# A change to a kernel

A Trainium2 kernel in raw Bass. Each change is traced through the code before it is run; then its result is given, and at the end why.

## The inputs

The reference program's inputs, by name, type and shape:

~~~text
L0_attn_x: float32 [1, 2048, 128]
L0_attn_Wq: float32 [128, 128]
L0_attn_bq: float32 [128]
L0_attn_Wk: float32 [128, 128]
L0_attn_bk: float32 [128]
L0_attn_Wv: float32 [128, 128]
L0_attn_bv: float32 [128]
L0_attn_Wo: float32 [128, 128]
L0_attn_bo: float32 [128]
L0_ffn_router_w: float32 [16, 128]
L0_ffn_gate_up_proj: float32 [16, 128, 256]
L0_ffn_down_proj: float32 [16, 128, 128]
L0_ffn_shared_gate_w: float32 [512, 128]
L0_ffn_shared_up_w: float32 [512, 128]
L0_ffn_shared_down_w: float32 [128, 512]
L0_c: float32 [1, 128]
L0_wmod: float32 [128, 768]
L1_attn_Wk: float32 [128, 16]
L1_attn_Wv: float32 [128, 16]
L1_attn_Wq: float32 [8, 128, 16]
L1_attn_Wp: float32 [128, 128]
L1_attn_bp: float32 [128]
L1_ffn_W_r: float32 [128, 128]
L1_ffn_W_k: float32 [128, 128]
L1_ffn_W_v: float32 [128, 128]
L1_ffn_mu_r: float32 [128]
L1_ffn_mu_k: float32 [128]
L1_c: float32 [1, 128]
L1_wmod: float32 [128, 768]
~~~

## The kernel

This version passes the check below. Parts that the changes do not touch are left out, as marked.

~~~python
import concourse.bass as bass
from concourse import mybir
from contextlib import ExitStack
F32 = mybir.dt.float32
BF16 = mybir.dt.bfloat16
ALU = mybir.AluOpType
ACT = mybir.ActivationFunctionType
AX = mybir.AxisListType
S = 2048
NC_ = 4
CH = 512
EPS = 1e-5
NEG = -1e30
LEAD = 5
NT = 31
PW = 129
U32 = mybir.dt.uint32
I32 = mybir.dt.int32
def adaln_two_layers(nc, A, out):
    ctx = ExitStack()
    with ctx:
# ... lines 22 to 26 left out
        sems, counts = {}, {}
        def sem(name):
            if name not in sems:
                sems[name] = ctx.enter_context(nc.semaphore(name))
                counts[name] = 0
            return sems[name]
        def add(eng, fn, sig=None, after=(), by=1):
            tok = None
            if sig is not None:
                sem(sig)
                counts[sig] += by
                tok = (sig, counts[sig])
            queues[eng].append((fn, sig, by, [t for t in after if t is not None]))
            return tok
        def dma(dst, src, sig, after=(), eng="sp"):
# ... lines 42 to 52 left out
        Qs = sb("Qs", [128, 16, 2 * CH], BF16)
        Q1 = Qs[:, :, :].rearrange("p h n -> p (h n)").rearrange("p (h n) -> p h n", h=8)
        Ks = sb("Ks", [128, 8, S], BF16)
        Va = sb("Va", [128, 16, 16, 32])
        V1 = sb("V1", [128, 16, 32])
        xs = sb("xs", [128, 16, 128])
        hT = sb("hT", [128, 1 + S])
        xh = sb("xh", [128, 8, 128])
        PT = [sb(f"PT{i}", [128, 1024]) for i in range(4)]
# ... lines 62 to 68 left out
        Os = sb("Os", [128, 2, CH])
        rl = sb("rl", [128, 16, 16])
        vw = sb("vw", [128, 2, 4, 128])
        vwT = sb("vwT", [128, 2, CH])
# ... lines 73 to 87 left out
        XP = sb("XP", [128, 16, PW])
        OH = sb("OH", [128, 16, 16])
        OHb = sb("OHb", [128, 16, 16], BF16)
        Ub = sb("Ub", [128, 128], BF16)
        onesb = sb("onesb", [128, 128], BF16)
        LT = sb("LT", [128, 16, 16])
        iti = sb("iti", [128, 33], I32)
        itf = sb("itf", [128, 33])
# ... lines 96 to 98 left out
        sgT, suT = sb("sgT", [128, CH]), sb("suT", [128, CH])
        sdT = sb("sdT", [128, 4, 128])
# ... lines 101 to 104 left out
        mur, muk, omr, omk = (sb(n, [128, 1]) for n in ("mur", "muk", "omr", "omk"))
        desc = sb("desc", [128, 16])
# ... lines 107 to 115 left out
        lg, eq, wv_ = (rt[:, 4 * i:4 * i + 4, :] for i in range(3))
        lm = sb("lm", [128, 16])
        wm = sb("wm", [128, 4])
        At = [pb("At0", [128, 1024]), pb("At1", [128, 1024])]
        Sb = [pb("Sb0", [128, CH]), pb("Sb1", [128, CH])]
        Ob = pb("Ob", [128, CH])
        Mb = pb("Mb", [128, CH])
# ... lines 123 to 130 left out
        lx = [dma(xs[:, 0:4, :], xd[:, 0:4, :], "ld_x0")]
# ... lines 132 to 142 left out
        dma(wm_sb[0][:, 256:768], A["L0_wmod"][:, 256:768], "ld_wm")
        lw = dma(wm_sb[1][:, 0:768], A["L1_wmod"], "ld_wm")
        def load_rest():
            for dst, src in ((woT[:, :], A["L0_attn_Wo"]),
                             (boB[:, :], A["L0_attn_bo"].partition_broadcast(128)),
                             (bpB[:, :], A["L1_attn_bp"].partition_broadcast(128)),
                             (rwT[:, :], A["L0_ffn_router_w"]),
                             (sgT[:, :], A["L0_ffn_shared_gate_w"]), (suT[:, :], A["L0_ffn_shared_up_w"]),
                             (sdT[:, :, :], A["L0_ffn_shared_down_w"].rearrange("(b f) h -> f b h", f=128)),
                             (wk1[:, :], A["L1_attn_Wk"]), (wv1[:, :], A["L1_attn_Wv"]),
                             (wq1[:, :], A["L1_attn_Wq"].rearrange("c d q -> c (d q)")),
                             (wp1[:, :], A["L1_attn_Wp"]),
                             (wr[:, :], A["L1_ffn_W_r"]), (wkk[:, :], A["L1_ffn_W_k"]), (wvv[:, :], A["L1_ffn_W_v"]),
                             (mur[:, :], col(A["L1_ffn_mu_r"])), (muk[:, :], col(A["L1_ffn_mu_k"]))):
                t = dma(dst, src, "ld_w1")
            return t
        free = {k: None for k in ("M", "O", "S0", "S1", "A0", "A1")}
        t_mh = add("po", lambda e: e.memset(mh[:, :], -0.5), "c1")
        c0 = add("po", lambda e: e.memset(idf[:, :], 0.0), "c0")
        t_id = add("po", lambda e: e.affine_select(out=idf[:, :], in_=idf[:, :], compare_op=ALU.not_equal, fill=1.0,
                                                   base=0, pattern=[[-1, 128]], channel_multiplier=1), "c1", [c0])
        t_one = add("po", lambda e: e.memset(hT[:, 0:1], 0.0), "c1")
        c2 = add("dv", lambda e: e.memset(onesf[:, :], 1.0), "c2")
        t_qz = [add("dv", lambda e: e.memset(Qs[:, :, 0:CH].bitcast(F32), 0.0), "c2")]
        t_va = [add("po", lambda e: e.memset(Va[:, 0:4, :, :], 1.0), "c4")]
        def more_constants():
            add("po", lambda e: e.memset(mq[:, :], 0.0), "c0")
            c0 = add("po", lambda e: e.memset(mk[:, :], 0.0), "c0")
            add("po", lambda e: e.affine_select(out=mq[:, :], in_=mq[:, :], compare_op=ALU.is_ge, fill=NEG,
                                                base=0, pattern=[[-1, 128]], channel_multiplier=1), "c1", [c0])
            add("po", lambda e: e.affine_select(out=mk[:, :], in_=mk[:, :], compare_op=ALU.is_ge, fill=NEG,
                                                base=0, pattern=[[1, 128]], channel_multiplier=-1), "c1")
            add("po", lambda e: e.iota(iti[:, 0:32], [[1, 32]], base=0, channel_multiplier=0), "c5")
            add("po", lambda e: e.iota(iti[:, 32:33], [[1, 1]], base=0, channel_multiplier=1), "c5")
            add("po", lambda e: e.memset(Ub[:, :], 1.0), "c5")
            add("po", lambda e: e.memset(onesb[:, :], 1.0), "c5")
            c5 = add("po", lambda e: e.memset(XP[:, 0, :], 0.0), "c5")
# ... lines 180 to 193 stand in the diff
            return add("dv", lambda e: e.tensor_tensor(cs[:, :], cc[:, :], csg[:, :], ALU.mult), "dv_set", [t, lc])
        def mod_columns(items, ready):
            for i, k in items:
                j = (0, 1, 3, 4)[k]
                tm = add("pe", lambda e, i=i, j=j, k=k: e.matmul(Mb[:, 4 * i + k:4 * i + k + 1],
                         wm_sb[i][:, 128 * j:128 * j + 128], cs[:, i:i + 1], start=True, stop=True),
                         "pe_set", [ready, tcs, free["M"]])
            for i in range(2):
# ... lines 202 to 205 left out
                t = add("dv", lambda e, i=i, o=o, ks=ks: e.tensor_copy(mc[:, i, ks[0]:ks[-1] + 1], Mb[:, o:o + len(ks)]), "dv_set", [tm])
                t = add("dv", lambda e, i=i, ks=ks: e.tensor_scalar(mc[:, i, ks[0] + 1:ks[-1] + 1:2], mc[:, i, ks[0] + 1:ks[-1] + 1:2],
                                                                    1.0, None, ALU.add), "dv_set", [t])
                free["M"] = t
                for k in ks:
                    tmc[i, k] = t
        def gates():
            for i in range(2):
                t = add("dv", lambda e, i=i: e.tensor_scalar(cb[:, i, :], onesf[:, :], cs[:, i:i + 1], None, ALU.mult),
                        "dv_set", [tcs, c2])
            for i in range(2):
                for k, j in enumerate((2, 5)):
                    g = 2 * i + k
                    tm = add("pe", lambda e, i=i, j=j, g=g: e.matmul(Mb[:, 128 * g:128 * g + 128],
                             cb[:, i, :], wm_sb[i][:, 128 * j:128 * j + 128], start=True, stop=True), "pe_set", [t, lw, free["M"]])
            Mv = Mb[:, :].rearrange("p (g n) -> p g n", g=4)
            add("dv", lambda e: e.tensor_scalar(gt[:, 0, :, :], Mv, 0.0, 2.0, ALU.is_ge, ALU.mult), "dv_set", [tm])
            gf = gB[:, :, :].rearrange("p g n -> p (g n)")
            t2 = add("dv", lambda e: e.tensor_copy(gf, Mb[:, :]), "dv_set")
            free["M"] = t2
            t2 = add("dv", lambda e: e.scalar_tensor_tensor(PT[2][:, CH:], gf, -1.0, gf, ALU.mult, ALU.max), "dv_set", [t2])
            t2 = add("dv", lambda e: e.tensor_scalar(PT[2][:, CH:], PT[2][:, CH:], 0.25, None, ALU.max), "dv_set", [t2])
            return add("dv", lambda e: e.scalar_tensor_tensor(gf, PT[2][:, 0:CH], -1.0, PT[2][:, CH:], ALU.add, ALU.mult), "dv_set", [t2])
        def scale_w(w, g):
            return add("po", lambda e: e.tensor_tensor(w[:, :], w[:, :], gB[:, g, :], ALU.mult), "po_set", [tg, l1])
        xh_tok = [None, None]
        ln_tok = {}
        def ln_a(c, x_ready, xt=None):
            own = xt is None
            xh_free = xh_tok[c % 2] if own else t_zx
            if xt is None:
                xt = lambda t: xh[:, t % 8, :]
            for t_ in range(4 * c, 4 * c + 4):
                a = add("dv", lambda e, t_=t_: e.bn_stats(st[:, t_, :], xs[:, t_, :]), "dv_ln", [x_ready])
            for t_ in range(4 * c, 4 * c + 4):
                a = add("dv", lambda e, t_=t_: e.bn_aggr(mv[:, t_, :], st[:, t_, :]), "dv_ln", [a])
            cs_ = slice(4 * c, 4 * c + 4)
            b = add("po", lambda e: e.tensor_scalar(ve[:, cs_], mv[:, cs_, 1], EPS, None, ALU.add), "po_ln", [a])
            b = add("po", lambda e: e.tensor_tensor(rs[:, cs_], ve[:, cs_], mh[:, :], ALU.pow), "po_ln", [b, t_mh])
            ln_tok[c] = (b, xh_free, xt, own)
        def ln_n(c):
            b, xh_free, xt, own = ln_tok[c]
            for t_ in range(4 * c, 4 * c + 4):
                d = add("dv", lambda e, t_=t_: e.tensor_scalar(xt(t_), xs[:, t_, :], mv[:, t_, 0:1], rs[:, t_:t_ + 1],
                                                               ALU.subtract, ALU.mult), "dv_xh", [b, xh_free])
            ln_tok[c] = (d, xt, own)
        def ln_b(c, layer, second, bank, bkey, hT_free):
            d, xt, own = ln_tok[c]
            k = 2 if second else 0
            for j in range(4):
                p = add("pe", lambda e, j=j: e.transpose(bank[:, 128 * j:128 * j + 128], xt(4 * c + j), idf[:, :]),
                        "pe_ln", [d, free[bkey], t_id])
            f = add("ac", lambda e: e.activation(hT[:, 1 + CH * c:1 + CH * c + CH], bank, ACT.Identity,
# ... lines 259 to 264 left out
        def hc(c, a=0, b=CH):
            return hT[:, 1 + CH * c + a:1 + CH * c + b]
        split_state = {"n": 0, "wr": [[], []]}
        def split(bank, bkey, ready, rows, bias, scale, place, sub="po"):
            n = split_state["n"]
            split_state["n"] += 1
            s = n % 2
            prev = split_state["wr"][s]
            f = qf[0:rows, s, :]
            if bias is None:
                a = add("ac", lambda e: e.activation(f, bank[0:rows, :], ACT.Copy, scale=scale), "ac_sp", [ready] + prev)
            else:
                a = add("ac", lambda e: e.activation(f, bank[0:rows, :], ACT.Identity, bias=bias, scale=scale), "ac_sp",
                        [ready, tbq] + prev)
            free[bkey] = a
# ... lines 280 to 286 stand in the diff
        RUNS = {"q": ((0, 3, 0), (3, 2, 1), (5, 1, 2)), "k": ((0, 3, 0), (3, 2, 0), (5, 1, 0))}
        def store_rows(kind, scr, parts, sig, tok):
            rows, _, n = parts.shape
            for j, k, p0 in RUNS[kind]:
                src = parts[:, p0:p0 + k, :] if kind == "k" else parts[:, p0:p0 + 1, :].to_broadcast([rows, k, n])
                t = dma(scr[j:j + k].rearrange("s p n -> p s n"), src, sig, [tok])
            return t
        t_q, t_k, t_v, hts = [], [], [], []
        def slab0(which, c, parts, tok):
            cols = slice(CH * c, CH * c + CH) if which == "k" else slice(CH * (c % 2), CH * (c % 2) + CH)
            scr = scratch[which][:, :, CH * c:CH * c + CH]
            tw = store_rows(which, scr, parts, f"sw{which}{c}", tok)
            for par in range(2):
                slab = Ks[48 * par:48 * par + 48, :, cols] if which == "k" else Qs[48 * par:48 * par + 48, par:16:2, cols]
# ... lines 301 to 304 left out
        def project_k(c, bank, key):
            p = add("pe", lambda e: e.matmul(bank[:, :], wkT[:, :], hc(c), start=True, stop=True), "pe_pr", [hts[c][0], free[key], l0])
            t_k.append(split(bank, key, p, 128, bk[:, :], 1.0, lambda parts, g: slab0("k", c, parts, g), "dv")[1])
        def project_q(c, bank=Mb, key="M", sub="po"):
            p = add("pe", lambda e: e.matmul(bank[:, :], wqT[:, :], hc(c), start=True, stop=True), "pe_pr", [hts[c][0], free[key], l0])
            t_q.append(split(bank, key, p, 128, bqs[:, :], 8.0 ** -0.5, lambda parts, g: slab0("q", c, parts, g), sub)[1])
        def project_v(c):
            for j in range(4):
                p = add("pe", lambda e, j=j: e.matmul(Ob[:, 128 * j:128 * j + 128], hc(c, 128 * j, 128 * j + 128), wvT[:, :],
                                                      start=True, stop=True), "pe_pr", [free["O"], hts[c][0], lv])
            for j in range(4):
                t = add("dv", lambda e, j=j: e.tensor_tensor(
                    Va[:, 4 * c + j, :, 0:8], Ob[:, 128 * j:128 * j + 128].rearrange("p (h d) -> p h d", d=8),
                    bvB[:, :].rearrange("p (h d) -> p h d", d=8), ALU.add), "dv_v", [p, t_va[c], lv])
            free["O"] = t
            t_v.append(t)
        def turn0(c):
            hts.append(ln_b(c, 0, False, At[c % 2][:, 0:CH], f"A{c % 2}", None))
        def output_bias0(c):
            return add("po", lambda e: e.tensor_tensor(xs[:, 4 * c:4 * c + 4, :], xs[:, 4 * c:4 * c + 4, :],
                       boB[:, :].unsqueeze(1).to_broadcast([128, 4, 128]), ALU.add), "po_xb", [hts[c][1], t_dn])
        def attention(L, units, smm, stmm, vmm, width, dcols, d_ready, shift_dst, wout, t_wout, x_ready, s_ready, st_ready,
                      before=(), hooks=(), on_chunk=None):
# ... lines 328 to 337 left out
            def at(step, fn):
                later.setdefault(step, []).append(fn)
# ... lines 340 to 351 left out
                free[f"S{b}"] = add("dv", lambda e: e.tensor_reduce(mx[:, u, 4 * qt + h4, kb:kb + 1], Sb[b][:, 0:n], AX.X, ALU.max),
                               f"at_mx", [p])
# ... lines 354 to 356 left out
                    a = add("dv", lambda e: e.tensor_reduce(nm[:, u, :], mx[:, u, :, 0:nk], AX.X, ALU.max, negate=True),
                            f"at_nm", [free[f"S{b}"]])
# ... lines 359 to 361 left out
                    a = add("po", lambda e: e.tensor_copy(z[:, :, 0], nv), f"at_n3", [a])
                    a = add("po", lambda e: e.tensor_tensor(rv, nv, z[:, :, 0], ALU.subtract), f"at_n3", [a])
                    a = add("po", lambda e: e.tensor_copy(z[:, :, 1], rv), f"at_n3", [a])
                    t_n3 = add("po", lambda e: e.tensor_tensor(z[:, :, 2], rv, z[:, :, 1], ALU.subtract), f"at_n3", [a])
# ... lines 366 to 393 left out
            def emit_pv(j, pair):
# ... lines 395 to 399 left out
                for i in range(2):
                    g = 2 * pair + i
                    p = add("pe", lambda e, g=g, i=i: e.matmul(Ob[32 * g:32 * g + 32, lo:CH], vmm(u, kt, g),
                            PT[slot][:, CH * i + lo:CH * i + CH], start=(kt == 0), stop=True,
                            skip_group_check=(kt > 0), tile_position=(0, 32 * g)), f"at_pv", [ex_tok[(j, pair)], free["O"], d_ready(u, kt)])
# ... lines 405 to 407 left out
            def finish(u, j, p):
# ... lines 409 to 413 left out
                def turn():
# ... lines 415 to 422 left out
                        w = add("dv", lambda e, qt=qt: e.tensor_tensor(
                            vw[:, c % 2, qt, 4 * dcols * quad:4 * dcols * quad + 4 * dcols].rearrange("p (g d) -> p g d", d=dcols),
                            Mq[:, 4 * qt:4 * qt + 4, 0:dcols],
                            rl[:, u, 4 * qt:4 * qt + 4].unsqueeze(2).to_broadcast([128, 4, dcols]), ALU.mult),
                            f"at_vw", [r, vw_tok[c % 2]])
                    free["M"] = w
                    if quad == nq - 1:
# ... lines 430 to 438 left out
                        def project(a):
# ... lines 440 to 444 left out
                            xv = xs[:, 4 * c:4 * c + 4, :]
                            x = add("dv", lambda e: e.tensor_tensor(xv, xv, Mb[:, :].rearrange("p (t n) -> p t n", t=4), ALU.add),
                                    f"at_x", [p, ("po_xb", counts["po_xb"])])
# ... lines 448 to 454 left out
            now = [-2]
# ... lines 456 to 494 left out
            while later:
                now[0] += 1
# ... lines 497 to 504 left out
        def s0(u, _):
# ... lines 506 to 508 left out
            for qt, kb in order:
                for h4 in range(4):
                    hd = 4 * quad + h4
                    q0 = CH * (c % 2) + 128 * qt
                    r.append((qt, h4, kb, [((0, CH), Qs[0:96, hd, q0:q0 + 128], Ks[0:96, hd // 2, CH * kb:CH * kb + CH], True, True)]))
            return r
        def st0(u, kt, pair):
            c, quad = units0[u]
            q0 = CH * (c % 2)
            return 0, [((CH * i, CH * i + CH), Ks[0:99, (4 * quad + 2 * pair + i) // 2, 128 * kt:128 * kt + 128],
                        Qs[0:99, 4 * quad + 2 * pair + i, q0:q0 + CH], True, True) for i in range(2)]
        def sh0(u, h4):
            c, quad = units0[u]
            return Qs[96:99, 4 * quad + h4, CH * (c % 2):CH * (c % 2) + CH]
        R = {}
        def route(c, bank, key):
            ts = slice(4 * c, 4 * c + 4)
            R[c] = ln_b(c, 0, True, bank[:, :], key, hts[c][0])
            for j in range(4):
                p = add("pe", lambda e, j=j: e.matmul(bank[:, 16 * j:16 * j + 16], hc(c, 128 * j, 128 * j + 128), rwT[:, :],
                                                      start=True, stop=True), "ff_lg", [R[c][0], free[key], l1])
            a = add("dv", lambda e: e.tensor_copy(lg, bank[:, 0:64].rearrange("p (t n) -> p t n", t=4)), "ff_r", [p])
            free[key] = a
# ... lines 532 to 538 stand in the diff
        def next_q(c, x, p, at, now):
            if c + 2 < 4:
# ... lines 541 to 604 stand in the diff
        for t in range(15):
# ... lines 606 to 613 stand in the diff
            v = Kf[:, K0:K0 + n]
            K0 += n
            return v
        cmp_ = kv(256).rearrange("p (n k) -> p n k", n=16)
        tot, til, sta, end, s128 = (kv(16) for _ in range(5))
        post = kv(256).rearrange("p (t n) -> p t n", t=16)
# ... lines 620 to 627 stand in the diff
        a = add("dv", lambda e: e.tensor_reduce(sta, cmp_, AX.X, ALU.add), "ff_p", [a])
        add("dv", lambda e: e.tensor_tensor(end, sta, til, ALU.add), "ff_p", [a])
        a = add("dv", lambda e: e.tensor_scalar(s128, sta, 128.0, None, ALU.mult), "ff_p")
        t_end = a
        a = add("dv", lambda e: e.tensor_tensor(post, Mb[:, 0:256].rearrange("p (t n) -> p t n", t=16), sq(s128.unsqueeze(1)),
                                                ALU.add), "ff_p", [a])
        free["M"] = a
        a = add("dv", lambda e: e.tensor_tensor(post, post, OH[:, :, :], ALU.mult), "ff_p", [a])
        a = add("dv", lambda e: e.tensor_reduce(posf, post, AX.X, ALU.add), "ff_p", [a])
        t_pos = add("dv", lambda e: e.tensor_copy(posu[:, :], posf), "ff_p", [a])
        t_sc = add("ac", lambda e: e.activation(XP[:, :, 128], lm[:, :], ACT.Sigmoid), "ff_sc", [R["oh"], t_zx])
        a = add("dv", lambda e: e.tensor_tensor(cm2, end.unsqueeze(1).to_broadcast([128, NT, 16]),
                                                itf[:, 0:NT].unsqueeze(2).to_broadcast([128, NT, 16]), ALU.is_le), "ff_p", [t_end])
        a = add("dv", lambda e: e.tensor_reduce(ef, cm2, AX.X, ALU.add), "ff_p", [a])
        a = add("dv", lambda e: e.tensor_scalar(ef, ef, 15.0, 128.0, ALU.min, ALU.mult), "ff_p", [a])
        a = add("dv", lambda e: e.tensor_scalar(ef, ef, itf[:, 32:33], None, ALU.add), "ff_p", [a])
        t_idx = add("dv", lambda e: e.tensor_copy(idxu[:, :], ef), "ff_p", [a])
        off = lambda v: bass.IndirectOffsetOnAxis(ap=v, axis=0)
        for t in range(16):
# ... lines 647 to 654 stand in the diff
        wall = A["L0_ffn_experts"]
        wtok, wfree = {}, {}
        def fetch_w(i):
            wtok[i] = add("po", lambda e: e.indirect_dma_start(out=Wt[i % NW], out_offset=None, in_=wall,
                          in_offset=off(idxu[:, i:i + 1])), f"wt{i % NW}", [t_idx, pv0, wfree.get(i - NW)], by=16)
        for i in range(NW):
            fetch_w(i)
        xtok = {}
        for b_ in range(0, NT, 4):
            e_ = min(b_ + 4, NT)
# ... lines 665 to 706 stand in the diff
        hs_t, gu_t, a_t, at_t, rf = {}, {}, {}, {}, {}
        def st_t1(i):
            k = i % 2
            p = add("pe", lambda e: e.transpose(banks["t1"][k], XS[:, i, 0:128], idf[:, :]), "m_t1", [xtok[i], bf["t1"][k]])
            bf["t1"][k] = hs_t[i] = add("ac", lambda e: e.activation(hS[i % 4], banks["t1"][k], ACT.Identity,
                bias=mc[:, 0, 2:3], scale=mc[:, 0, 3:4]), "m_h", [p, gu_t.get(i - 4), pv0])
        def st_gu(i):
            k = i % 2
            gu_t[i] = p = add("pe", lambda e: e.matmul(banks["gu"][k], hS[i % 4], Wt[i % NW][:, 0:256], start=True, stop=True),
                              "m_gu", [hs_t[i], wtok[i], bf["gu"][k]])
            G, U, sc = banks["gu"][k][:, 0:128], banks["gu"][k][:, 128:256], XS[:, i, 128:129]
            a = add("ac", lambda e: e.activation(sgS[i % 4], G, ACT.Sigmoid, scale=sc), "m_sg", [p, rf.get((i - 4, "sg"))])
            b = add("dv", lambda e: e.scalar_tensor_tensor(sgS[i % 4], G, sc, sgS[i % 4], ALU.mult, ALU.mult), "m_d", [a])
            d = add("dv", lambda e: e.scalar_tensor_tensor(acS[i % 4], U, sc, sgS[i % 4], ALU.mult, ALU.mult), "m_d",
# ... lines 721 to 723 left out
        def st_t2(i):
# ... lines 725 to 728 left out
        def st_y(i):
            k = i % 2
            p = add("pe", lambda e: e.matmul(banks["y"][k], aT[i % 4], Wt[i % NW][:, 256:384], start=True, stop=True), "m_y",
                    [at_t[i], bf["y"][k]])
            rf[i, "y"] = wfree[i] = p
            y = add("dv", lambda e: e.tensor_tensor(YS[:, i, :], banks["y"][k], gB[:, 1, :], ALU.mult), "m_ys", [p])
            bf["y"][k] = y
            if i % 4 == 3 or i == NT - 1:
                b_ = i // 4 * 4
# ... lines 738 to 752 stand in the diff
                        in_offset=off(posu[:, t:t + 1])), f"yg{c}", [R["yd"], t_sx], by=16)
            xv = xs[:, 4 * c:4 * c + 4, :]
            xd1[c] = add("dv", lambda e, xv=xv, c=c: e.tensor_tensor(xv, xv, XP[:, 4 * c:4 * c + 4, 0:128], ALU.add), "ff_x", [g])
        F = {"down": hfree}
        t_q1, t_kk, t_v1s, h1 = [], [], [], []
        def setup1n(c):
            ln_a(c, xd1[c])
            ln_n(c)
        def setup1a(c, bank, key):
# ... lines 762 to 768 stand in the diff
                scr = scratch["k1"][:, :, cols]
                tw = store_rows("k", scr, parts, f"k1w{c}", g)
                return [tw, dma(Ks[0:96, 7, cols], scr.rearrange("j d n -> (j d) n"), f"k1{c}", [tw, pv0])]
            def place_q(parts, g):
                scr = scratch["q1"][:, :, cols]
# ... lines 774 to 787 stand in the diff
        def s1(u, _):
            c, quad = units1[u]
            r = []
            for qt in range(4):
                for kb in range(c + 1):
                    for h4 in range(4):
                        qap = Q1[0:96, 4 * quad + h4, CH * c + 128 * qt:CH * c + 128 * qt + 128]
                        n = CH if kb < c else 128 * (qt + 1)
                        m = [((0, n), qap, Ks[0:96, 7, CH * kb:CH * kb + n], True, True)]
                        if kb == c:
                            m.append(((n - 128, n), idb[:, :], mq[:, :], False, True))
                        r.append((qt, h4, kb, m))
            return r
        def st1(u, kt, pair):
# ... lines 802 to 805 left out
            for i in range(2):
                hd = 4 * quad + 2 * pair + i
                r.append(((CH * i + lo, CH * i + CH), Ks[0:99, 7, 128 * kt:128 * kt + 128],
                          Q1[0:99, hd, CH * c + lo:CH * c + CH], True, True))
                if diag:
                    r.append(((CH * i + lo, CH * i + lo + 128), idb[:, :], mk[:, :], False, True))
# ... lines 812 to 818 left out
        mt = Vf[:, 3072:3072 + 10 * CH].rearrange("p (a n) -> p a n", n=CH)
        def mix_start(c, x, p, at, now):
            s = 5 * (c % 2)
            xr, xk, kr, sr, vv = (mt[:, s + i, :] for i in range(5))
            hp = hT[:, CH * c:CH * c + CH]
            old = mixed.get(c - 2)
            def a0():
                mixed[c, "h"] = ln_b(c, 1, True, Mb[:, :], "M", h1[c][0])
# ... lines 827 to 833 stand in the diff
                mixed[c, "xk"] = d
                mixed[c, "d"] = d2
            def a1b():
                p = add("pe", lambda e: e.matmul(Mb[:, :], wkk[:, :], xk, start=True, stop=True), "cm_p", [mixed[c, "xk"], free["M"]])
                a = add("dv", lambda e: e.tensor_scalar(kr, Mb[:, :], 0.0, None, ALU.max), "cm_d", [p])
                free["M"] = a
                mixed[c, "k"] = add("dv", lambda e: e.tensor_tensor(kr, kr, kr, ALU.mult), "cm_d", [a])
            def a2():
                for j in range(4):
                    p = add("pe", lambda e, j=j: e.matmul(Mb[:, 128 * j:128 * j + 128], xr[:, 128 * j:128 * j + 128], wr[:, :],
                                                          start=True, stop=True), "cm_p", [mixed[c, "d"], free["M"]])
                free["M"] = mixed[c, "s"] = add("ac", lambda e: e.activation(sr, Mb[:, :], ACT.Sigmoid), "cm_a", [p])
            def a3():
                for j in range(4):
                    p = add("pe", lambda e, j=j: e.matmul(Mb[:, 128 * j:128 * j + 128], kr[:, 128 * j:128 * j + 128], wvv[:, :],
                                                          start=True, stop=True), "cm_p", [mixed[c, "k"], free["M"], t_wvv])
                a = add("dv", lambda e: e.tensor_tensor(vv, sr, Mb[:, :], ALU.mult), "cm_d", [p, mixed[c, "s"]])
                free["M"] = a
                mixed[c] = a
                xv = xs[:, 4 * c:4 * c + 4, :]
                a = add("dv", lambda e: e.tensor_tensor(xv, xv, vv.rearrange("p (t n) -> p t n", t=4), ALU.add), "cm_d",
                        [a, mixed[c, "h"][1]])
                mixed["out"] = dma(out.rearrange("a (t p) n -> p (a t) n", p=128)[:, 4 * c:4 * c + 4, :], xv, "st_out", [a])
            for k, fn in ((1, lambda: ln_a(c, x)), (4, lambda: ln_n(c)), (6, a0), (7, a1), (9, a1b), (10, a2), (12, a3)):
                at(now + k, fn)
        attention(1, units1, s1, st1, lambda u, kt, g: V1[:, kt, :], width1, 16, lambda u, kt: t_v1s[kt // 4],
                  lambda u, h4: Q1[96:99, 4 * units1[u][1] + h4, CH * units1[u][0]:CH * units1[u][0] + CH],
# ... lines 861 to 870 stand in the diff
        block = ctx.enter_context(nc.Block())
        @block.sync
        def _(e):
            tail = queues["sp"].pop()
            run("sp", e)
            for s, v in tail[3]:
                e.wait_ge(sems[s], v)
# ... lines 878 to 884 left out
        def _(e):
            run("ac", e)
        @block.gpsimd
        def _(e):
            run("po", e)
_TURNED = ('L0_attn_Wq', 'L0_attn_Wk', 'L0_attn_Wv', 'L0_attn_Wo', 'L0_ffn_router_w', 'L0_ffn_shared_gate_w',
           'L0_ffn_shared_up_w', 'L0_ffn_shared_down_w', 'L1_ffn_W_r', 'L1_ffn_W_k', 'L1_ffn_W_v')
def kernel(**inputs):
# ... lines 893 to 899 left out
    given['L0_ffn_experts'] = _np.concatenate([given.pop('L0_ffn_gate_up_proj').reshape(2048, 256),
                                               given.pop('L0_ffn_down_proj').reshape(2048, 128)], axis=1)
# ... lines 902 to 914 left out
~~~

## The check

Each version is built for the chip and then run in the instruction-level simulator with its race detector on. The run must end, and the outputs must be finite and agree with the reference within bounds. A version can fail by a data race, a semaphore race, a deadlock, NaN or inf, wrong values, a read of memory that it has not written, or a refusal by the build. The simulator fills memory that was never written with NaN and refuses most reads of bytes that still belong to an earlier tile.

## Change 1, to the kernel above

~~~diff
--- before.py
+++ after.py
@@ -180,14 +180,18 @@
             t_ub = add("po", lambda e: e.affine_select(out=Ub[:, :], in_=Ub[:, :], compare_op=ALU.is_gt, fill=0.0,
                                                        base=0, pattern=[[1, 128]], channel_multiplier=-1), "c5", [c5])
             t_zx = dma(sorted_x.rearrange("(i p) n -> p i n", p=128), XP[:, 0:1, :].to_broadcast([128, NT, PW]), "zx", [c5], eng="po")
+            return t_ub, t_zx
+        def late_constants():
             t_v1 = add("dv", lambda e: e.memset(V1[:, :, :], 1.0), "c2")
             for n in range(16):
-                add("dv", lambda e, n=n: e.memset(desc[:, n:n + 1], float(16 - n)), "c2")
+                t_de = add("dv", lambda e, n=n: e.memset(desc[:, n:n + 1], float(16 - n)), "c2")
             t_it = add("dv", lambda e: e.tensor_copy(itf[:, :], iti[:, :]), "dv_it", [t_ub])
             add("dv", lambda e: e.tensor_scalar(k128[:, :], itf[:, 0:16], 128.0, None, ALU.mult), "dv_it", [t_it])
-            add("dv", lambda e: e.tensor_tensor(LT[:, :, :], itf[:, 0:16].unsqueeze(2).to_broadcast([128, 16, 16]),
-                                                itf[:, 0:16].unsqueeze(1).to_broadcast([128, 16, 16]), ALU.is_gt), "dv_it", [t_it])
-            return t_ub, t_zx, t_v1
+            t_it = add("dv", lambda e: e.tensor_tensor(LT[:, :, :], itf[:, 0:16].unsqueeze(2).to_broadcast([128, 16, 16]),
+                                                       itf[:, 0:16].unsqueeze(1).to_broadcast([128, 16, 16]), ALU.is_gt), "dv_it", [t_it])
+            add("dv", lambda e: e.tensor_scalar(omr[:, :], mur[:, :], -1.0, 1.0, ALU.mult, ALU.add), "dv_om", [l1])
+            t_om = add("dv", lambda e: e.tensor_scalar(omk[:, :], muk[:, :], -1.0, 1.0, ALU.mult, ALU.add), "dv_om")
+            R.update(v1=t_v1, desc=t_de, it=t_it, om=t_om)
         tmc = {}
         def mod_silu():
             t = add("ac", lambda e: e.activation(csg[:, :], cc[:, :], ACT.Sigmoid), "ac_set", [lc])
@@ -280,7 +284,7 @@
             p = [q3[0:rows, s, i, :] for i in range(3)]
             b = add("ac", lambda e: e.activation(p[0], f, ACT.Copy), "ac_sp", [a])
             r = add(sub, lambda e: e.tensor_tensor(f, f, p[0], ALU.subtract), sub + "_sp", [b])
-            d = add("dv", lambda e: e.tensor_copy(p[1], f), "dv_sp", [r])
+            d = add(sub, lambda e: e.tensor_copy(p[1], f), sub + "_sp", [r])
             g = add(sub, lambda e: e.tensor_tensor(p[2], f, p[1], ALU.subtract), sub + "_sp", [d])
             split_state["wr"][s] = place(q3[0:rows, s, :, :], g)
             return split_state["wr"][s]
@@ -532,7 +536,7 @@
             b4 = lambda v: v.to_broadcast([128, 4, 16])
             a = add("dv", lambda e: e.tensor_reduce(lm[:, ts], lg, AX.X, ALU.max), "ff_r", [a])
             a = add("dv", lambda e: e.tensor_tensor(eq, lg, b4(lm[:, ts].unsqueeze(2)), ALU.is_equal), "ff_r", [a])
-            a = add("dv", lambda e: e.tensor_tensor(wv_, eq, b4(desc[:, :].unsqueeze(1)), ALU.mult), "ff_r", [a])
+            a = add("dv", lambda e: e.tensor_tensor(wv_, eq, b4(desc[:, :].unsqueeze(1)), ALU.mult), "ff_r", [a, R["desc"]])
             a = add("dv", lambda e: e.tensor_reduce(wm[:, :], wv_, AX.X, ALU.max), "ff_r", [a])
             a = add("dv", lambda e: e.tensor_tensor(OH[:, ts, :], wv_, b4(wm[:, :].unsqueeze(2)), ALU.is_equal), "ff_r", [a])
             R["oh"] = add("dv", lambda e: e.tensor_copy(OHb[:, ts, :], OH[:, ts, :]), "ff_r", [a])
@@ -541,64 +545,101 @@
                 q_free[c + 2] = [p]
                 at(now + 1, lambda: project_q(c + 2))
             if c < 3:
-                at(now + 1, lambda: ln_a(c, x, lambda t: XP[:, t, 0:128]))
-                at(now + 4, lambda: ln_n(c))
-                at(now + 6, lambda: route(c, Mb, "M"))
+                at(now + 3, lambda: ln_a(c, x, lambda t: XP[:, t, 0:128]))
+                at(now + 6, lambda: ln_n(c))
+                at(now + 8, lambda: route(c, Mb, "M"))
+        ams = [PT[2][:, 0:CH], PT[2][:, CH:], PT[3][:, 0:CH], PT[3][:, CH:]]
+        bsg, bt = (PT[i][:, :].rearrange("p (k n) -> p k n", k=2) for i in range(2))
+        am_free, bt_tok, bsg_tok = [None] * 4, [None, None], [None, None]
+        hfree, xd1, pend = {}, {}, []
+        def shared_up(c, bl):
+            k, s = bl % 2, bl % 4
+            pvs = ("at_pv", counts["at_pv"])
+            G, U = At[k][:, 0:CH], At[k][:, CH:]
+            for W, O_ in ((sgT, G), (suT, U)):
+                p = add("pe", lambda e, W=W, O_=O_: e.matmul(O_, W[:, 128 * bl:128 * bl + 128], hc(c), start=True, stop=True),
+                        "ff_sh", [R[c][0], free[f"A{k}"], l1])
+            a = add("ac", lambda e: e.activation(bsg[:, k, :], G, ACT.Sigmoid), "ff_sg", [p, bsg_tok[k], pvs])
+            b = add("dv", lambda e: e.tensor_tensor(bt[:, k, :], G, bsg[:, k, :], ALU.mult), "ff_d", [a, bt_tok[k], pvs])
+            bsg_tok[k] = b
+            d = add("dv", lambda e: e.tensor_tensor(ams[s], U, bt[:, k, :], ALU.mult), "ff_d", [b, am_free[s]])
+            bt_tok[k] = free[f"A{k}"] = d
+            hfree[c] = p
+            return s, d
+        def shared_down(c, bl, s, tok):
+            bank, key = ((Ob, "O"), (Sb[1], "S1"))[c % 2]
+            for j in range(4):
+                p = add("pe", lambda e, j=j: e.matmul(bank[:, 128 * j:128 * j + 128], ams[s][:, 128 * j:128 * j + 128], sdT[:, bl, :],
+                        start=(bl == 0 and j == 0), stop=True, skip_group_check=not (bl == 0 and j == 0)), "ff_y",
+                        [tok, free[key], t_dn])
+            am_free[s] = p
+            if bl == 3:
+                xv = xs[:, 4 * c:4 * c + 4, :]
+                x = add("dv", lambda e: e.tensor_tensor(xv, xv, bank[:, :].rearrange("p (t n) -> p t n", t=4), ALU.add), "ff_x", [p])
+                free[key] = x
+                xd1[c] = x
+        def shared_block(c, bl):
+            pend.append((c, bl) + shared_up(c, bl))
+            if len(pend) > 2:
+                shared_down(*pend.pop(0))
+        def shared_flush():
+            while pend:
+                shared_down(*pend.pop(0))
         tcs = mod_silu()
         ln_a(0, lx[0])
         mod_columns([(0, 0), (0, 1)], lwa)
         tbq = add("dv", lambda e: e.tensor_scalar(bqs[:, :], bq[:, :], 8.0 ** -0.5, None, ALU.mult), "dv_set", [l0])
+        ln_a(1, lx[1])
         ln_n(0)
-        ln_a(1, lx[1])
         turn0(0)
+        ln_n(1)
+        turn0(1)
+        ln_a(2, lx[2])
         project_k(0, Sb[1], "S1")
-        ln_n(1)
+        ln_n(2)
+        turn0(2)
+        ln_a(3, lx[3])
         project_q(0, Sb[0], "S0", "dv")
-        ln_a(2, lx[2])
-        turn0(1)
+        ln_n(3)
+        turn0(3)
+        for c in range(1, 4):
+            t_va.append(add("po", lambda e, c=c: e.memset(Va[:, 4 * c:4 * c + 4, :, :], 1.0), "c4"))
         project_k(1, Sb[1], "S1")
         project_v(0)
-        t_va += [add("po", lambda e, c=c: e.memset(Va[:, 4 * c:4 * c + 4, :, :], 1.0), "c4") for c in (1,)]
-        ln_n(2)
-        ln_a(3, lx[3])
-        turn0(2)
         project_k(2, Sb[0], "S0")
-        t_va += [add("po", lambda e, c=c: e.memset(Va[:, 4 * c:4 * c + 4, :, :], 1.0), "c4") for c in (2, 3)]
-        ln_n(3)
-        turn0(3)
+        project_v(1)
         project_k(3, Sb[1], "S1")
         t_idb = add("po", lambda e: e.tensor_copy(idb[:, :], idf[:, :]), "c1", [t_id])
         t_k1 = add("po", lambda e: e.memset(Ks[96:128, :, :].bitcast(U32), 0x3F803F80), "c4", [t_idb])
         t_qz.append(add("po", lambda e: e.memset(Qs[:, :, CH:2 * CH].bitcast(F32), 0.0), "c4", [t_k1]))
-        for c in range(1, 4):
+        for c in range(2, 4):
             project_v(c)
         l1 = load_rest()
         mod_columns([(0, 2), (0, 3), (1, 0), (1, 1), (1, 2), (1, 3)], lw)
         tg = gates()
-        t_ub, t_zx, t_v1 = more_constants()
+        t_ub, t_zx = more_constants()
         t_wo = scale_w(woT, 0)
         scale_w(boB, 0)
         scale_w(bpB, 2)
         t_wp = scale_w(wp1, 2)
         t_wvv = scale_w(wvv, 3)
         t_dn = add("po", lambda e: e.tensor_tensor(sdT[:, :, :], sdT[:, :, :], gB[:, 1, :].unsqueeze(1).to_broadcast([128, 4, 128]), ALU.mult), "po_set")
-        add("dv", lambda e: e.tensor_scalar(omr[:, :], mur[:, :], -1.0, 1.0, ALU.mult, ALU.add), "dv_om", [l1])
-        t_om = add("dv", lambda e: e.tensor_scalar(omk[:, :], muk[:, :], -1.0, 1.0, ALU.mult, ALU.add), "dv_om")
         for c in range(4):
             output_bias0(c)
         xd0 = attention(0, units0, s0, st0, lambda u, kt, g: Va[:, kt, 4 * units0[u][1] + g, :],
                         lambda u, kt: 16 if kt is None else 0, 8, lambda u, kt: t_v[kt // 4], sh0, woT, t_wo, None,
                         lambda u, kb: [t_k[kb], t_q[units0[u][0]]],
                         lambda u: [t_k1, t_q[units0[u][0]]],
-                        hooks=[(3, lambda: project_q(1))], on_chunk=next_q)
+                        hooks=[(3, lambda: project_q(1)), (12, late_constants)] +
+                              [(257 + bl, lambda bl=bl: shared_block(0, bl)) for bl in range(4)], on_chunk=next_q)
         pv0 = attention.last_pv
         Vf = Va[:, :, :, :].rearrange("p k h w -> p (k h w)")
         Kf = Ks[:, 0:6, :].rearrange("p k n -> p (k n)").bitcast(F32)
-        bt = Os
-        bsg = vwT
-        xd1 = {}
         ln_a(3, xd0[3], lambda t: XP[:, t, 0:128])
+        shared_block(1, 0)
         ln_n(3)
+        for bl in range(1, 4):
+            shared_block(1, bl)
         route(3, Sb[0], "S0")
         p = add("pe", lambda e: e.matmul(Mb[:, 0:256], Ub[:, :], OHb[:, :, :].rearrange("p t n -> p (t n)"),
                                          start=True, stop=True), "ff_rk", [R["oh"], free["M"], t_ub])
@@ -606,8 +647,8 @@
             p = add("pe", lambda e, t=t: e.matmul(Mb[:, 16 * t + 16:256].rearrange("p (t n) -> p t n", n=16), onesb[:, :],
                     OHb[:, t:t + 1, :].to_broadcast([128, 15 - t, 16]), start=False, stop=True, skip_group_check=True), "ff_rk")
         for t in range(16):
-            p = add("pe", lambda e, t=t: e.matmul(Sb[1][:, 0:16], onesb[:, :], OHb[:, t, :], start=(t == 0), stop=(t == 15)),
-                    "ff_rk", [free["S1"]])
+            p = add("pe", lambda e, t=t: e.matmul(Sb[0][:, 0:16], onesb[:, :], OHb[:, t, :], start=(t == 0), stop=(t == 15)),
+                    "ff_rk", [free["S0"]])
         K0 = 3968
         def kv(n, *shape):
             nonlocal K0
@@ -620,8 +661,8 @@
         cm2 = kv(16 * NT).rearrange("p (i n) -> p i n", i=NT)
         posf, ef = kv(16), kv(NT)
         sq = lambda v: v.to_broadcast([128, 16, 16])
-        a = add("dv", lambda e: e.tensor_copy(tot, Sb[1][:, 0:16]), "ff_p", [p])
-        free["S1"] = a
+        a = add("dv", lambda e: e.tensor_copy(tot, Sb[0][:, 0:16]), "ff_p", [p, R["it"]])
+        free["S0"] = a
         a = add("dv", lambda e: e.tensor_tensor(cmp_, sq(tot.unsqueeze(2)), sq(k128[:, :].unsqueeze(1)), ALU.is_gt), "ff_p", [a])
         a = add("dv", lambda e: e.tensor_reduce(til, cmp_, AX.X, ALU.add), "ff_p", [a])
         a = add("dv", lambda e: e.tensor_tensor(cmp_, LT[:, :, :], sq(til.unsqueeze(1)), ALU.mult), "ff_p", [a])
@@ -647,8 +688,9 @@
             t_sx = add("po", lambda e, t=t: e.indirect_dma_start(out=sorted_x, out_offset=off(posu[:, t:t + 1]),
                        in_=XP[:, t, :], in_offset=None), "sx", [t_pos, t_sc, R[3][1], t_zx], by=16)
         XS = Vf[:, 0:NT * PW].rearrange("p (i n) -> p i n", i=NT)
-        NW = 5
-        Wt = [Vf[:, 4000 + 384 * i:4384 + 384 * i] for i in range(NW)]
+        NW = 16
+        Qf = Qs[:, :, :].rearrange("p h n -> p (h n)").bitcast(F32)
+        Wt = [Qf[:, 384 * i:384 * i + 384] for i in range(NW)]
         ring = lambda k: [Vf[:, 5920 + 512 * k + 128 * i:5920 + 512 * k + 128 * i + 128] for i in range(4)]
         hS, sgS, acS, aT = (ring(k) for k in range(4))
         YS = Kf[:, 0:NT * 128].rearrange("p (i n) -> p i n", i=NT)
@@ -665,42 +707,9 @@
             t = dma(XS[:, b_:e_, :], sorted_x.rearrange("(i p) n -> p i n", p=128)[:, b_:e_, :], f"xs{b_}", [t_sx, pv0])
             for i in range(b_, e_):
                 xtok[i] = t
-        ams = [PT[2][:, 0:CH], PT[2][:, CH:], PT[3][:, 0:CH], PT[3][:, CH:]]
-        am_free, bt_tok, bsg_tok = [None] * 4, [None, None], [None, None]
-        hfree = {}
-        def shared_up(c, bl):
-            k, s = bl % 2, bl % 4
-            G, U = At[k][:, 0:CH], At[k][:, CH:]
-            for W, O_ in ((sgT, G), (suT, U)):
-                p = add("pe", lambda e, W=W, O_=O_: e.matmul(O_, W[:, 128 * bl:128 * bl + 128], hc(c), start=True, stop=True),
-                        "ff_sh", [R[c][0], free[f"A{k}"], l1])
-            a = add("ac", lambda e: e.activation(bsg[:, k, :], G, ACT.Sigmoid), "ff_sg", [p, bsg_tok[k]])
-            b = add("dv", lambda e: e.tensor_tensor(bt[:, k, :], G, bsg[:, k, :], ALU.mult), "ff_d", [a, bt_tok[k]])
-            bsg_tok[k] = b
-            d = add("dv", lambda e: e.tensor_tensor(ams[s], U, bt[:, k, :], ALU.mult), "ff_d", [b, am_free[s]])
-            bt_tok[k] = free[f"A{k}"] = d
-            hfree[c] = p
-            return s, d
-        def shared_down(c, bl, s, tok):
-            bank, key = ((Ob, "O"), (Sb[0], "S0"))[c % 2]
-            for j in range(4):
-                p = add("pe", lambda e, j=j: e.matmul(bank[:, 128 * j:128 * j + 128], ams[s][:, 128 * j:128 * j + 128], sdT[:, bl, :],
-                        start=(bl == 0 and j == 0), stop=True, skip_group_check=not (bl == 0 and j == 0)), "ff_y",
-                        [tok, free[key], t_dn])
-            am_free[s] = p
-            if bl == 3:
-                xv = xs[:, 4 * c:4 * c + 4, :]
-                x = add("dv", lambda e: e.tensor_tensor(xv, xv, bank[:, :].rearrange("p (t n) -> p t n", t=4), ALU.add), "ff_x", [p])
-                free[key] = x
-                xd1[c] = x
-        pend = []
-        for c in range(4):
-            for bl in range(4):
-                pend.append((c, bl) + shared_up(c, bl))
-                if len(pend) > 2:
-                    shared_down(*pend.pop(0))
-        for x in pend:
-            shared_down(*x)
+        for bl in range(4):
+            shared_block(2, bl)
+        shared_flush()
         banks = {"t1": [At[0][:, 0:128], At[0][:, CH:CH + 128]], "gu": [At[1][:, 0:256], At[1][:, CH:CH + 256]],
                  "t2": [Sb[0][:, 0:128], Sb[1][:, 0:128]], "y": [Ob[:, 0:128], Mb[:, 0:128]]}
         bf = {"t1": [free["A0"]] * 2, "gu": [free["A1"]] * 2, "t2": [free["S0"], free["S1"]], "y": [free["O"], free["M"]]}
@@ -738,15 +747,18 @@
                 R["yd"] = dma(sorted_y.rearrange("(i p) n -> p i n", p=128)[:, b_:i + 1, :], YS[:, b_:i + 1, :], "yd", [y])
             if i + NW < NT:
                 fetch_w(i + NW)
-        for i in range(NT + 4):
+        for i in range(NT + 6):
             if i < NT:
                 st_t1(i)
-            for lag, fn in ((1, st_gu), (2, st_t2), (3, st_y)):
+            for lag, fn in ((2, st_gu), (4, st_t2), (6, st_y)):
                 if 0 <= i - lag < NT:
                     fn(i - lag)
         free["A0"], free["A1"] = bf["t1"][(NT - 1) % 2], bf["gu"][(NT - 1) % 2]
         free["S0"], free["S1"] = bf["t2"]
         free["O"], free["M"] = bf["y"]
+        for bl in range(4):
+            shared_block(3, bl)
+        shared_flush()
         for c in range(4):
             for t in range(4 * c, 4 * c + 4):
                 g = add("po", lambda e, t=t: e.indirect_dma_start(out=XP[:, t, 0:128], out_offset=None, in_=sorted_y,
@@ -762,7 +774,7 @@
             h1.append(ln_b(c, 1, False, bank, key, F["down"][c]))
             add("po", lambda e: e.tensor_tensor(xs[:, 4 * c:4 * c + 4, :], xs[:, 4 * c:4 * c + 4, :],
                 bpB[:, :].unsqueeze(1).to_broadcast([128, 4, 128]), ALU.add), "po_xb", [h1[c][1]])
-        def setup1b(c, bank, key):
+        def setup1b(c, bank, key, sub="po"):
             h = h1[c][0]
             cols = slice(CH * c, CH * c + CH)
             def place_k(parts, g):
@@ -774,14 +786,14 @@
                 tw = store_rows("q", scr, parts, f"q1w{c}", g)
                 return [tw, dma(Q1[0:96, :, cols], scr.rearrange("j (d h) n -> (j d) h n", h=8), f"q1{c}", [tw, pv0])]
             p = add("pe", lambda e: e.matmul(bank[0:16, :], wk1[:, :], hc(c), start=True, stop=True), "pe_p1", [h, free[key]])
-            t_kk.append(split(bank, key, p, 16, None, 1.0, place_k)[1])
+            t_kk.append(split(bank, key, p, 16, None, 1.0, place_k, sub)[1])
             p = add("pe", lambda e: e.matmul(bank[:, :], wq1[:, :], hc(c), start=True, stop=True), "pe_p1", [free[key]])
-            t_q1.append(split(bank, key, p, 128, None, 128.0 ** -0.5, place_q)[1])
+            t_q1.append(split(bank, key, p, 128, None, 128.0 ** -0.5, place_q, sub)[1])
             for j in range(4):
                 p = add("pe", lambda e, j=j: e.matmul(bank[:, 128 * j:128 * j + 16], hc(c, 128 * j, 128 * j + 128), wv1[:, :],
                                                       start=True, stop=True), "pe_p1", [free[key]])
             t = add("dv", lambda e: e.tensor_copy(V1[:, 4 * c:4 * c + 4, 0:16], bank[:, :].rearrange("p (t n) -> p t n", t=4)[:, :, 0:16]),
-                    "dv_v", [p, t_v1])
+                    "dv_v", [p, R["v1"]])
             free[key] = t
             t_v1s.append(t)
         units1 = [(c, q) for c in range(4) for q in range(2)]
@@ -827,7 +839,7 @@
             def a1():
                 h = mixed[c, "h"][0]
                 hb = mixed[max(c - 1, 0), "h"][0]
-                add("dv", lambda e: e.tensor_scalar(xr, hc(c), mur[:, 0:1], None, ALU.mult), "cm_d", [h, hb, old, t_om, t_one])
+                add("dv", lambda e: e.tensor_scalar(xr, hc(c), mur[:, 0:1], None, ALU.mult), "cm_d", [h, hb, old, R["om"], t_one])
                 d = add("dv", lambda e: e.tensor_scalar(xk, hc(c), muk[:, 0:1], None, ALU.mult), "cm_d")
                 d = add("dv", lambda e: e.scalar_tensor_tensor(xk, hp, omk[:, 0:1], xk, ALU.mult, ALU.add), "cm_d", [d])
                 d2 = add("dv", lambda e: e.scalar_tensor_tensor(xr, hp, omr[:, 0:1], xr, ALU.mult, ALU.add), "cm_d")
@@ -861,10 +873,11 @@
                   wp1, t_wp, None,
                   lambda u, kb: [t_kk[kb], t_q1[units1[u][0]]],
                   lambda u: [t_k1, t_q1[units1[u][0]]] + t_kk[0:units1[u][0] + 1],
-                  before=[lambda: setup1n(0), lambda: setup1n(1), lambda: setup1a(0, Mb[:, :], "M"), lambda: setup1b(0, Mb, "M"),
-                          lambda: setup1a(1, Ob[:, :], "O"), lambda: setup1b(1, Ob, "O"), 16, lambda: setup1n(2),
-                          lambda: setup1a(2, Mb[:, :], "M"), lambda: setup1b(2, Mb, "M")],
-                  hooks=[(1, lambda: ln_a(3, xd1[3])), (3, lambda: ln_n(3)), (4, lambda: setup1a(3, Mb[:, :], "M")), (5, lambda: setup1b(3, Mb, "M"))],
+                  before=[lambda: setup1n(0), lambda: setup1a(0, Mb[:, :], "M"), lambda: setup1n(1), lambda: setup1b(0, Mb, "M", "dv"),
+                          lambda: setup1a(1, Ob[:, :], "O"), lambda: setup1b(1, Ob, "O", "dv"), lambda: setup1n(2),
+                          lambda: setup1a(2, Mb[:, :], "M")],
+                  hooks=[(1, lambda: setup1b(2, Mb, "M")), (3, lambda: ln_a(3, xd1[3])), (5, lambda: ln_n(3)),
+                         (6, lambda: setup1a(3, Mb[:, :], "M")), (7, lambda: setup1b(3, Mb, "M"))],
                   on_chunk=mix_start)
         t_out = mixed["out"]
         queues["sp"].append((None, None, 0, [t_out]))
~~~

### Trace

1. The hunks, in order.
- Late constants (V1, desc, itf, k128, LT, omr, omk) move into `late_constants`, with tokens in `R`.
- `split` moves the `p[1]` copy to `sub`.
- The `wv_` op gains `R["desc"]`.
- `next_q` delays its ln and route by 2 steps.
- The shared-expert code moves earlier: bsg/bt in PT[0]/PT[1], ams in PT[2]/PT[3], banks Ob and Sb[1].
- The prologue is reordered.
- Hooks at 12 and 257..260 are added, and `shared_block(1, ...)` surrounds the route of chunk 3.
- Rank totals move from Sb[1] to Sb[0].
- NW goes 5 to 16, with Wt in Qs.
- `shared_block(2, ...)` comes before the experts and `shared_block(3, ...)` after them.
- Expert lags become 2, 4, 6.
- `setup1b` gains `sub`; the tokens become `R["v1"]` and `R["om"]`; the before list and hooks change.

2. Late constants. Are they written before their first read? The hook is at step 12. The first route follows chunk 0, whose 4 units take 16 kt each, so it comes after step 60. desc, tot and V1 readers wait on `R["desc"]`, `R["it"]` and `R["v1"]`, and mix waits on `R["om"]`. `l1` is assigned before attention. Closed. These are DVE tokens waited for by DVE ops: the code orders even a Vector-to-Vector read by semaphore.

3. Split. With `sub="po"`, fp32 to bf16 `tensor_copy` runs in SBUF on GpSimd, which is legal, and r, d, g each wait on the previous token. With "dv" the chain is the same. The next use of slot s waits on `prev`, the place tokens, which follow g. Closed.

4. Prologue. `ln_a(c)` captures `xh_tok[c % 2]`. `ln_a(2)` stands after `turn0(0)`, and `ln_a(3)` after `turn0(1)`. `t_va` holds four entries before `project_v(1)`. `t_k` is appended 0, 1, 2, 3 and `t_v` likewise. Closed.

5. Shared blocks in the hooks. Sixteen units of 16 kt give steps 0..255. `pvs = ("at_pv", counts["at_pv"])` covers the PVs emitted before the call. Whether the last PV is emitted by step 257 stands in left-out lines; nothing printed contradicts it. Downs start at the third append: (0,0) at 259, (0,1) at 260, then (0,2) and (0,3) beside `shared_block(1, 0)` and `(1, 1)`, then (1,0) and (1,1). Chunk 0 accumulates in Ob and chunk 1 in Sb[1]. Route 3 and the rank totals use Sb[0] and Mb, so no group's bits are cleared by another. `start` is set once, at bl 0, j 0; the Trainium skill (PSUM) says later matmuls without first_mm overwrite where bits are clear and add where set, which is what the four column blocks need. (2,0) waits on `free["O"]`, which is x(0). Closed on the printed lines.

6. Weights in Qs. Qs holds 16*1024 bf16 = 32768 bytes per partition, or 8192 fp32; 16 slots of 384 end at 6144. The first fetch waits on `pv0`, after all layer-0 readers of Qs. Slot 0 is refilled for i=16 after `wfree[0]`, set in st_y(0) at index 6; st_gu(16) runs at index 18 on `wtok[16]`. The last refill is i=14 to 30. Does the Q1 DMA overwrite live weights? It follows q parts, `h1[c]`, `xd1[c]` and the gather on `R["yd"]`, thus all y matmuls. Closed.

7. Lags. st_t1(i) needs `gu_t[i-4]`, issued at index i-2. st_t2(i) at i+4 would need `rf[i-4, "y"]`, set at i+2. The last y is i=30 at index 36, and range(37) reaches it. The transposes and gu, t2, y banks alternate by k with their own tokens. PE order t1(i), gu(i-2), t2(i-4), y(i-6) always waits on older work, so no cycle forms. The ring-token lines left out cannot be checked further.

8. Layer-1 setup. `setup1b(2)` moves to step 1 and `setup1b(3)` to step 7. Units take 4, 4, 8, 8, 12, 12, ... kt, so chunk 2 starts at step 24 and chunk 3 at 48. t_kk is appended 0, 1, 2, 3. `setup1n(1)` uses xh half 1, and `setup1n(2)` comes after `setup1a(0)` has set half 0. Closed.

9. Chunk 3 of the shared expert. The writer is `x = add("dv", ... tensor_tensor(xv, xv, bank...), "ff_x", [p])` for c=3, in `shared_flush()` after the expert loop. The reader is `xd1[c] = add("dv", ... tensor_tensor(xv, xv, XP[...]), "ff_x", [g])` on the same xs[:, 12:16, :]. Does g cover x(3)? g is the last gather on yg3, whose waits are `[R["yd"], t_sx]`. `R["yd"]` is a store of YS waiting on `[y]`, and y(30) is a Vector op ahead of all of `shared_block(3, ...)`. In the old order every x(c) stood before the y ops on the Vector queue, so m_ys, then yd, then yg proved x finished. For c=0, 1, 2 that still holds. For c=3 it does not.

10. Can anything else close it? Between x(3) and the reader stand the adds for c=0, 1, 2, which wait on yg0..yg2, none of them after x(3). `shared_block(3, ...)` puts nothing on GpSimd, so the gathers inherit no wait on it. `free["S1"] = x` is read only by later PE work. `xd1[3] = x` is overwritten by the loop and never passed as a wait. So the Vector write and the Vector read-modify-write of xs chunk 3 have queue order only. The Trainium skill (VectorE) says the DRAIN does not make a same-engine read-after-write safe and that AWS's compiler wants a semaphore. It also says one intervening op removed the stale read on silicon, and three stand here, so values would probably be right; a detector that goes by semaphores would still report the pair.

11. Weighing. Deadlock, space and uninitialised reads close. The PT and Ob reuse at step 257 rests on unseen lines. The pair on xs[:, 12:16, :] is unordered on every schedule, because the yd chain that covered it now ends before the write. The forecast is a data race; the doubt is whether the detector takes Vector queue order as enough.

Verdict before the run: it fails with a data race (chance of passing: 33 in 100).

### Result

The version failed with a data race.

~~~text
RaceCondition: Single-core race (core 0)
READ(xs) without proper synchronization with prior op WRITE(xs) which is DVE instruction #1494, but this READ is only synchronized with DVE instructions through #1493.
Prior Instruction I-10637 : DVE TensorTensor wait:S[ff_y]>=64 out=[dt.float32@xs_set+1536:[[2048, 128], [1, 512]]] in=[dt.float32@xs_set+1536:[[2048, 128], [1, 512]], dt.float32@Sb1_set:[[512, 128], [1, 512]]] op=AluOpType.add  update:S[ff_x]++1
Current Instruction I-10645 : DVE TensorTensor wait:S[yg3]>=64 out=[dt.float32@xs_set+1536:[[2048, 128], [1, 512]]] in=[dt.float32@xs_set+1536:[[2048, 128], [1, 512]], dt.float32@XP_set+1548:[[2064, 128], [129, 4], [1, 128]]] op=AluOpType.add  update:S[ff_x]++1
~~~

## Trying a fix

Steps 9 and 10 found this fault. DVE instruction #1494, I-10637, is x(3), waiting for `ff_y` at 64 and reading `Sb1_set`. I-10645 is the add of the gathered rows, waiting only for `yg3` at 64. Both cover `xs_set+1536`, chunk 3. Passing the old `xd1[c]` as a wait orders them.

~~~diff
--- before.py
+++ after.py
@@ -765,5 +765,5 @@
                         in_offset=off(posu[:, t:t + 1])), f"yg{c}", [R["yd"], t_sx], by=16)
             xv = xs[:, 4 * c:4 * c + 4, :]
-            xd1[c] = add("dv", lambda e, xv=xv, c=c: e.tensor_tensor(xv, xv, XP[:, 4 * c:4 * c + 4, 0:128], ALU.add), "ff_x", [g])
+            xd1[c] = add("dv", lambda e, xv=xv, c=c: e.tensor_tensor(xv, xv, XP[:, 4 * c:4 * c + 4, 0:128], ALU.add), "ff_x", [g, xd1[c]])
         F = {"down": hfree}
         t_q1, t_kk, t_v1s, h1 = [], [], [], []
~~~

The wait list is built before `xd1[c]` is reassigned, so each add waits for its own chunk's shared-expert add, already ahead of it on the Vector queue; no cycle arises. All printed `ff_x` increments come from that queue in order, so the counts stay meaningful. The patch takes no space. The remaining risk is a second fault hidden behind this one, such as reuse of PT, or of `Ob` at step 257, in left-out lines. A pass is more likely than not. Chance of passing: 77 in 100.

The patched version passed the check.

The run confirms that the wait on the old `xd1[c]` orders the chunk 3 pair and that no second fault lay behind it in the simulator; the patched version was not run on a chip. It cures the fault and keeps every move of the change. For c = 0, 1, 2 the wait repeats an order that already held. The forecast named left-out lines only as a risk. The wait could also stand on the gathers of chunk 3, since the add already waits for them; that form was not run.

## Why change 1 failed

The deciding rule, from the message, is that Vector queue order does not count as completion. The Trainium skill's VectorE page also asks for a semaphore on a same-engine read-after-write.

Before the change, every `x` stood ahead of the `y` ops, so the chain `m_ys`, `yd`, `yg3` proved it complete.

That page measured one intervening Vector op as removing the stale read. Three adds stand here, so likely only the checker objects; not run on a chip.

The trace in hindsight. The forecast of a data race was right. Step 9 decided it, by following the gathers' waits back to a point before the moved add, and step 10 ruled out the other waits and correctly counted three Vector ops in between. Step 1 is wrong in one place: the calls of `shared_block(1, ...)` stand around `ln_n(3)`, and all of them come before `route(3, Sb[0], "S0")`; this does not touch the verdict. Step 5 rested on left-out attention lines for the last PV at step 257, and step 7 on left-out ring tokens; the patched version shares both, so the check accepts them. The doubt in step 11, whether queue order is enough for the detector, is settled by the message: it is not.

To carry over. When a block of compute is moved past a loop, list its reads and writes of shared buffers and check that each later access that conflicts with one of them (two matmuls or transposes on TensorE apart) still has a wait chain that starts at or after the completion of the moved access or, on the same engine, an explicit drain between the two. A chain through a DMA that used to cover the write may now end before it, and Vector queue order does not replace it.
